# A change to a kernel

A Trainium2 kernel in raw Bass. Each change is traced through the code before it is run; then its result is given, and at the end why.

## The inputs

The reference program's inputs, by name, type and shape:

~~~text
x: float32 [32, 128, 512]
ctx_512: float32 [32, 128, 128]
g_xattn: float32 [1]
g_ffn: float32 [1]
L0_ffn_Wr: float32 [512, 7]
L0_ffn_br: float32 [7]
L0_ffn_gate_bias: float32 [7]
L0_ffn_Wup: float32 [7, 512, 512]
L0_ffn_bup: float32 [7, 512]
L0_ffn_Wgate: float32 [7, 512, 512]
L0_ffn_bgate: float32 [7, 512]
L0_ffn_Wdown: float32 [7, 512, 512]
L0_ffn_bdown: float32 [7, 512]
L0_ffn_Wsu: float32 [512, 512]
L0_ffn_bsu: float32 [512]
L0_ffn_Wsg: float32 [512, 512]
L0_ffn_bsg: float32 [512]
L0_ffn_Wsd: float32 [512, 512]
L0_ffn_bsd: float32 [512]
~~~

## The kernel

This version passes the check below. Parts that the changes do not touch are left out, as marked.

~~~python
import concourse.bass as bass
from concourse import mybir
from contextlib import ExitStack
import numpy as np
F32 = mybir.dt.float32
F16 = mybir.dt.float16
I32 = mybir.dt.int32
ALU = mybir.AluOpType
ACT = mybir.ActivationFunctionType
AX = mybir.AxisListType
P = 128
NB = 32
HID = 512
KT = HID // P
# ... lines 15 to 21 left out
E_R = 7
E_ALL = 8
TT = 256
EPS = 1e-5
WS = 64.0
BIG = 3.0e38
SLOT_TILES = NB * P * 2 // TT + E_R - 1
SH_TILES = NB * P // TT
SH_A = SH_TILES // 2
N_TILES = SLOT_TILES + SH_TILES
SH_B0 = SH_A + SLOT_TILES
# ... lines 33 to 41 left out
def program(nc, a, out):
    ctx = ExitStack()
    phase = ExitStack()
    with ctx:
        def sb(name, shape, dt, where=ctx):
            return where.enter_context(nc.sbuf_tensor(name, shape, dt))
# ... lines 48 to 50 left out
        xnd = nc.dram_tensor("xnd", (NB * P, 2 * HID), F16, kind="Internal").ap()
        idd = nc.dram_tensor("idd", (R_COLS * P, 1), F32, kind="Internal").ap()
        ysl = nc.dram_tensor("ysl", (SH_B0 * TT, HID), F32, kind="Internal").ap()
        X = sb("X", [P, NB, HID], F32)
        id16 = sb("id16", [P, P], F16)
        id32 = sb("id32", [P, P], F32)
        tri = sb("tri", [P, P], F16)
        one16 = sb("one16", [P, P], F16)
        gts = sb("gts", [P, 2], F32)
        tg = sb("tg", [P, 2], F32)
# ... lines 61 to 67 left out
        wr32 = sb("wr32", [P, KT, E_R], F32)
        wrs = sb("wrs", [P, 2, KT, E_R], F16)
        brb = sb("brb", [P, E_R], F32)
        gbb = sb("gbb", [P, E_R], F32)
        idx = sb("idx", [P, R_COLS], I32)
        pos = sb("pos", [P, NB, 2], I32)
        prb = sb("prb", [P, 2, NB], F32)
        etab = sb("etab", [P, N_TILES], I32)
        chg = sb("chg", [P, N_TILES], I32)
        tok = sb("tok", [P, NB], F32)
        idr = sb("idr", [R_COLS, P], F32)
# ... lines 79 to 84 stand in the diff
        xn32 = sa("xn32", [P, 2, HID], F32)
        qcat = sa("qcat", [P, 2, NH, 4, D], F16)
        kcat = sa("kcat", [P, 4, NKV, 2, 4, D], F16)
        qT = sa("qT", [P, 2, BLK, P], F16)
        kT = sa("kT", [P, 2, NKV, P], F16)
        negm = sa("negm", [P, 2, 2, BLK // 2], F16)
        negT = sa("negT", [BLK, 2, P], F16)
        Pt = sa("Pt", [P, 2, HPU, P], F32)
        Ps = sa("Ps", [P, 2, 2, HPU, P], F16)
        rec = sa("rec", [P, 2, NH // 2], F32)
# ... lines 95 to 118 stand in the diff
        bd = sb("bd", [P, 2, HID], F32)
        xs = sb("xs", [P, 2, 2, 2 * HID], F16)
        xT = sb("xT", [P, 2, 2, KT, TT], F16)
        u32 = sb("u32", [P, 2, KT, TT], F32)
        uhl = sb("uhl", [P, 2, KT, TT], F16)
# ... lines 124 to 135 stand in the diff
                  "xn_ready kh_ready qh_ready k_split v_ready q_split tk_done tq0_done tq1_done kT_ready qT0_ready qT1_ready "
# ... lines 137 to 143 stand in the diff
        neg_in = [sem(f"neg_in{j}") for j in range(2)]
        x_in = [sem(f"x_in{c}") for c in range(XC)]
        c_in = [sem(f"c_in{c}") for c in range(2)]
        w_in = [sem(f"w_in{j}") for j in range(2)]
        w_out = [sem(f"w_out{j}") for j in range(2)]
        x2_out = [sem(f"x2_out{j}") for j in range(4)]
# ... lines 150 to 160 left out
        Mb, Tb = PS[0], PS[1]
        Rb = PS[2]
        Ob = PS[3]
        Rb16 = [Rb[:, j, :].bitcast(F16).rearrange("p (n c) -> p n c", c=P) for j in range(2)]
        Obv = [Ob[:, j, 0:(NH // 2) * (D + 1)].rearrange("p (h c) -> p h c", c=D + 1) for j in range(2)]
        NT = [Ob[0:BLK, j, 384:384 + P // 2].bitcast(F16) for j in range(2)]
        LG = PS[0][:, 0, 0:NB * 8].rearrange("p (b e) -> p b e", e=8)
# ... lines 168 to 193 left out
        def over_tiles(tile):
            first, second = SH_A // 2, SH_B0 // 2
# ... lines 196 to 205 left out
        def _(sp):
# ... lines 207 to 210 left out
            for c in range(XC):
                sp.dma_start(X[:, c * n:(c + 1) * n, :], xv[:, c * n:(c + 1) * n, :]).then_inc(x_in[c], 16)
# ... lines 213 to 215 left out
                if c == 0:
                    load_w(0, 0)
                    load_w(1, 1)
                    sp.dma_start(gts[:, 0:1], a["g_xattn"].unsqueeze(0).to_broadcast([P, 1])).then_inc(S["const_in"], 16)
                    sp.dma_start(gts[:, 1:2], a["g_ffn"].unsqueeze(0).to_broadcast([P, 1])).then_inc(S["const_in"], 16)
                    sp.dma_start(brb[:, :], a["br"].unsqueeze(0).to_broadcast([P, E_R])).then_inc(S["const_in"], 16)
                    sp.dma_start(gbb[:, :], a["gbias"].unsqueeze(0).to_broadcast([P, E_R])).then_inc(S["const_in"], 16)
# ... lines 223 to 227 left out
            def store_w(half, par, last):
                b = number(half, par)
                sp.wait_ge(S["wlo_ready"], b + 1)
                sp.dma_start(wsc[bass.ds(b, 1)].rearrange("o l p r -> (o p) l r"),
                             whl[:, par, :, :, :].rearrange("p l h c -> p l (h c)")).then_inc(w_out[par], 16)
# ... lines 233 to 235 left out
            def body(half, par, quad):
                nx = follow(half, par, quad, 1)
                neg_rows(half, par, 1)
                if not (isinstance(half, int) and number(half, par) == 0):
                    pv = (half - 1, 1) if par == 0 else (half, 0)
                    store_w(*pv, nx is None)
                if nx is not None:
# ... lines 243 to 257 stand in the diff
                return {"cond": sp.value_load(chg[0:1, bass.ds(i, 1)], min_val=0, max_val=1)}
            def load_layer(l, e, par, cond):
                sp.dma_start(wb[:, par, l, :, :, :].rearrange("p k h c -> p k (h c)"),
                             wsc.rearrange("(e k) l p r -> e l p k r", k=KT)[bass.ds(e, 1), l].rearrange("o p k r -> (o p) k r"), **cond).then_inc(wl_in[l][par], 16)
            def load_bias(e, par, cond):
                sp.dma_start(bb[:, par, :, :].rearrange("p l k -> p (l k)"),
                             a["bcol"][bass.ds(e, 1)].rearrange("o p r -> (o p) r"), **cond).then_inc(bi_in[par], 16)
                sp.dma_start(bd[:, par, :], a["bdown"][bass.ds(e, 1), :].to_broadcast([P, HID]), **cond).then_inc(bi_in[par], 16)
            def store_y(i, par):
                sp.wait_ge(S["y_ready"], 2 * i + 2)
                sp.dma_start(ysl[bass.ds(i * TT, TT), :].rearrange("(t p) c -> p t c", p=P), yb[:, par, :, :]).then_inc(y_out[par], 16)
            def load_x(i, par, b):
# ... lines 270 to 282 stand in the diff
                    store_y(2 * h + par, par)
            def turn(i, par, cond2, cond3, xb=None):
                e2 = expert(i + 2)
                k2 = cond2(i + 2)
                if cond3 is not None:
# ... lines 288 to 290 left out
                load_layer(1, e2, par, k2)
                if xb is not None:
                    load_x(i + 2, par, xb)
                if cond3 is not None:
                    sp.wait_ge(S["l1_done"], 2 * i + 4)
                    load_layer(0, e3, 1 - par, k3)
                sp.wait_ge(S["l3_done"], 2 * i + 2)
                load_layer(2, e2, par, k2)
                store_y(i, par)
# ... lines 300 to 305 stand in the diff
            turn(SH_A - 2, 0, yes, yes)
            turn(SH_A - 1, 1, yes, other)
            for par in range(2):
                sp.wait_ge(y_out[par], 16 * (SH_A // 2))
            def early_row(n, par):
                need(sp, S["shared_in"], 2 * n + par - 1)
                sp.dma_start(ys[:, par, :], ysl[bass.ds((2 * n + par) * P, P), :]).then_inc(ys_in[par], 16)
            for par in range(2):
                early_row(0, par)
            first = SH_A // 2
            with sp.Fori(first, first + EARLY // 2 - 1) as h:
                for par in range(2):
                    turn(2 * h + par, par, other, other)
                    early_row(h - first + 1, par)
            with sp.Fori(first + EARLY // 2 - 1, SH_B0 // 2 - 1) as h:
                for par in range(2):
                    turn(2 * h + par, par, other, other)
            turn(SH_B0 - 2, 0, other, other, EARLY)
            turn(SH_B0 - 1, 1, other, None, EARLY + 2)
            def put(n, par):
                sp.wait_ge(added[par], 2 * n + 2)
                sp.dma_start(out[bass.ds(4 * n + 2 * par, 2)].rearrange("b p c -> p b c"), ob[:, 2 * par:2 * par + 2, :]).then_inc(o_out[par], 16)
# ... lines 328 to 342 left out
        def _(g):
            cp = [0]
            def link(ins):
                cp[0] += 1
                ins.then_inc(S["chainp"], 1)
                g.wait_ge(S["chainp"], cp[0])
            g.memset(eps[:, :], EPS).then_inc(S["id_ready"], 1)
            link(g.memset(id32[:, :], 0.0))
            link(g.memset(one16[:, :], 1.0))
            g.affine_select(out=id32[:, :], in_=id32[:, :], compare_op=ALU.not_equal, fill=1.0, base=0,
                            pattern=[[-1, P]], channel_multiplier=1).then_inc(S["id_ready"], 1)
            g.wait_ge(S["id_ready"], 2)
            g.tensor_copy(id16[:, :], id32[:, :]).then_inc(S["id_ready"], 1)
            g.affine_select(out=tri[:, :], in_=one16[:, :], compare_op=ALU.is_gt, fill=0.0, base=0,
                            pattern=[[1, P]], channel_multiplier=-1).then_inc(S["id_ready"], 1)
# ... lines 358 to 364 left out
            g.iota(tok[:, :], pattern=[[P, NB]], base=0, channel_multiplier=1, allow_small_or_imprecise_dtypes=True).then_inc(S["id_ready"], 1)
            g.iota(rev8[:, :], pattern=[[-1, 8]], base=8, channel_multiplier=0, allow_small_or_imprecise_dtypes=True).then_inc(S["id_ready"], 1)
            g.iota(it[:, :], pattern=[[1, SLOT_TILES]], base=0, channel_multiplier=0, allow_small_or_imprecise_dtypes=True).then_inc(S["id_ready"], 1)
            g.memset(etab[:, 0:SH_A], E_R).then_inc(S["idx_ready"], 1)
            g.memset(etab[:, SH_B0:N_TILES], E_R).then_inc(S["idx_ready"], 1)
            link(g.memset(idr[:, :], 0.0))
            g.dma_start(idd.rearrange("(c p) o -> c (p o)", p=P), idr[:, :]).then_inc(S["idz"], 16)
            def split_kq(half, par, quad):
# ... lines 373 to 375 left out
                g.tensor_tensor(kcat[:, quad, :, :, 1, :], cv.unsqueeze(2).to_broadcast([P, NKV, 2, D]),
                                kcat[:, quad, :, :, 0, :], ALU.subtract).then_inc(S["k_split"], 1)
                g.wait_ge(S["qh_ready"], b + 1)
                g.wait_ge(S["xn_ready"], b + 1)
                g.tensor_tensor(qcat[:, par, :, 0, :], xn32[:, par, :].rearrange("p (h d) -> p h d", d=D),
                                qcat[:, par, :, 1, :], ALU.subtract).then_inc(S["q_split"], 1)
            def low_p(half, par, u):
                g.wait_ge(S["exp_done"], 2 * (UNITS * (2 * half + par) + u + 1))
                g.tensor_tensor(Ps[:, u % 2, 1, :, :], Pt[:, u % 2, :, :], Ps[:, u % 2, 0, :, :], ALU.subtract).then_inc(S["plo_g"], 1)
            def residual(half, par):
                b = 2 * half + par
                g.wait_ge(S["att_ready"], 2 * b + 2)
                xv = X[:, bass.ds(b, 1), :].rearrange("p o c -> p (o c)")
                g.tensor_tensor(xv, xv, att[:, par, :], ALU.add).then_inc(S["x1_ready"], 1)
            def weights_lo(half, par):
                b = 2 * half + par
                g.wait_ge(S["whi_ready"], b + 1)
                g.tensor_tensor(whl[:, par, :, 1, :], wst[:, par, :, :], whl[:, par, :, 0, :], ALU.subtract).then_inc(S["wlo_ready"], 1)
# ... lines 394 to 408 left out
            def low2(i):
                for k in range(4):
                    g.wait_ge(S["x2n_ready"], 4 * i + k + 1)
                    g.wait_ge(S["x2h_ready"], 4 * i + k + 1)
                    g.tensor_tensor(xhl[:, k, 1, :], x2n[:, k, :], xhl[:, k, 0, :], ALU.subtract).then_inc(S["x2l_ready"], 1)
            with g.Fori(0, NB // 4) as i:
                low2(i)
            g.wait_ge(S["idz"], 16)
            g.wait_ge(S["rt_pos"], 1)
            g.wait_ge(S["id_ready"], 7)
            def scatter(h, first):
                for j in range(2):
# ... lines 421 to 423 left out
                    g.tensor_copy(sct[:, j, :, :], rpos[:, bass.ds((2 * h + j) * SB, SB), :]).then_inc(S["sct_ready"], 1)
                    g.tensor_copy(stk[:, j, :], tok[:, bass.ds((2 * h + j) * SB, SB)]).then_inc(S["sct_ready"], 1)
# ... lines 426 to 436 left out
            g.dma_start(idr[:, :], idd.rearrange("(c p) o -> c (p o)", p=P)).then_inc(S["id_load"], 16)
            for j in range(4):
                g.wait_ge(x2_out[j], 16 * (NB // 4))
            g.wait_ge(S["phaseC"], 1)
            g.wait_ge(S["idx_ready"], 3)
            def gather(i, par):
                g.wait_ge(S["xt_done"], 2 * i - 2)
                g.nop(nofuse=True)
                g.tensor_copy(ixr[:, par, :], idx[:, bass.ds(2 * (i - SH_A), 2)]).then_inc(S["ix_ready"], 1)
                g.wait_ge(S["ix_ready"], i - SH_A + 1)
                g.nop(nofuse=True)
                for t in range(2):
                    g.indirect_dma_start(out=xs[:, par, t, :], out_offset=None, in_=xnd,
                                         in_offset=bass.IndirectOffsetOnAxis(ap=ixr[:, par, t:t + 1], axis=0)).then_inc(xg_in[par], 16)
# ... lines 451 to 453 left out
            for par in range(2):
                g.wait_ge(y_out[par], 16 * (SH_B0 // 2))
            def fetch(n):
                for par in range(2):
# ... lines 458 to 460 left out
                    g.tensor_copy(ixf[:, 2 * par:2 * par + 2, :], pos[:, bass.ds(4 * n + 2 * par, 2), :]).then_inc(S["ix_ready"], 1)
                    g.wait_ge(S["ix_ready"], SLOT_TILES + 2 * n + par + 1)
                    g.nop(nofuse=True)
                    for k in range(2):
                        for t in range(2):
                            slot = 2 * par + t
                            g.indirect_dma_start(out=yg[:, slot, k, :], out_offset=None, in_=ysl,
                                                 in_offset=bass.IndirectOffsetOnAxis(ap=ixf[:, slot, k:k + 1], axis=0)).then_inc(yg_in[par], 16)
# ... lines 469 to 472 left out
        def _(act):
            act.wait_ge(S["const_in"], 64)
            act.activation(tg[:, :], gts[:, :], ACT.Tanh).then_inc(S["tanh_done"], 1)
            act.wait_ge(S["id_ready"], 1)
# ... lines 477 to 484 left out
            def high(half, par, quad):
# ... lines 486 to 492 left out
                act.activation(qcat[:, par, :, 1:3, :], X[:, bass.ds(b, 1), :].rearrange("p o (h d) -> p (o h) d", d=D).unsqueeze(2).to_broadcast([P, NH, 2, D]),
                               ACT.Identity, bias=ln[:, 1, bass.ds(b, 1)], scale=ln[:, 0, bass.ds(b, 1)]).then_inc(S["qh_ready"], 1)
# ... lines 495 to 498 left out
            def exps(half, par, u):
                n = UNITS * (2 * half + par) + u
                need(act, S["pv_done"], n - 1)
                for odd in range(2):
# ... lines 503 to 505 left out
                    act.activation(Pt[:, u % 2, heads, :].rearrange("p h s -> p (h s)"), Tb[:, odd, :], ACT.Exp, scale=float(D) ** -0.5).then_inc(S["exp_done"], 1)
            def weights_hi(half, par):
                b = 2 * half + par
                act.wait_ge(S["w64_ready"], b + 1)
                if not (isinstance(b, int) and b < 2):
                    act.wait_ge(w_out[par], 16 * half)
# ... lines 512 to 515 left out
            def body(half, par, quad):
# ... lines 517 to 522 left out
                if isinstance(half, int) and (half, par) == ROOTS:
# ... lines 524 to 526 left out
                if after is not None:
# ... lines 528 to 535 left out
            def norm2(i, first):
                for k in range(4):
                    b = 4 * i + k
                    if not first:
                        act.wait_ge(S["t2_done"], b - 3)
                        act.wait_ge(x2_out[k], 16 * i)
                    act.activation(xhl[:, k, 0, :], X[:, bass.ds(b, 1), :].rearrange("p o c -> p (o c)"),
                                   ACT.Identity, bias=ln2[:, 1, bass.ds(b, 1)], scale=ln2[:, 0, bass.ds(b, 1)]).then_inc(S["x2h_ready"], 1)
# ... lines 544 to 552 stand in the diff
                act.activation(xT[:, par, :, :, 0:P], PS[3][:, 0, :].bitcast(F16).rearrange("p (h k c) -> p h k c", h=2, k=KT),
                               ACT.Copy).then_inc(S["xTa_ready"], 1)
            def up_out(i, par, n_loads):
                for hf in range(2):
                    act.wait_ge(S["l1_done"], 2 * i + hf + 1)
# ... lines 558 to 560 left out
                    for m in range(2 * hf, 2 * hf + 2):
                        ins = act.activation(u32[:, par, m, :], PS[0][:, hf, bass.ds((m % 2) * TT, TT)], ACT.Identity,
                                             bias=bb[:, par, 0, m:m + 1], scale=1.0 / WS)
                    ins.then_inc(S["u_ready"], 2 // 2)
            def gate_out(i, par):
                for hf in range(2):
                    act.wait_ge(S["l2_done"], 2 * i + hf + 1)
                    need(act, S["g_ready"], 2 * i - 1 + hf)
                    for m in range(2 * hf, 2 * hf + 2):
                        ins = act.activation(sl[:, m, :], PS[1][:, hf, bass.ds((m % 2) * TT, TT)], ACT.Silu,
                                             bias=bb[:, par, 1, m:m + 1], scale=1.0 / WS)
# ... lines 572 to 577 stand in the diff
                if not last:
                    evac_x(i + 1, 1 - par)
                gate_out(i, par)
                if not last:
                    up_out(i + 1, 1 - par, loads_of(half + par))
            for lo, hi, *of in over_tiles(tile):
                with act.Fori(lo, hi) as h:
# ... lines 585 to 587 left out
        def _(v):
            cv = [0]
            def link(ins):
                cv[0] += 1
                ins.then_inc(S["chain"], 1)
                v.wait_ge(S["chain"], cv[0])
            n = NB // XC
            v.wait_ge(S["wr_in"], 16)
            v.tensor_scalar(wr32[:, :, :], wr32[:, :, :], WS, None, ALU.mult).then_inc(S["wrs_ready"], 1)
# ... lines 597 to 618 left out
            def late_stats1(part):
# ... lines 620 to 623 left out
                if part == 1:
# ... lines 625 to 630 left out
                    v.tensor_tensor(wrs[:, 1, :, :], wr32[:, :, :], wrs[:, 0, :, :], ALU.subtract).then_inc(S["wrs_ready"], 1)
            def norm1(half, par):
                b = 2 * half + par
                need(v, S["q_split"], b - 1)
                v.tensor_scalar(xn32[:, par, :], X[:, bass.ds(b, 1), :].rearrange("p o c -> p (o c)"), ln[:, 0, bass.ds(b, 1)],
                                ln[:, 1, bass.ds(b, 1)], ALU.mult, ALU.add).then_inc(S["xn_ready"], 1)
# ... lines 637 to 644 left out
            def maxes(half, par, u):
# ... lines 646 to 648 left out
                for odd in range(2):
                    v.wait_ge(S["m_done"], 2 * (UNITS * b + u) + odd + 1)
                    v.tensor_reduce(negm[:, u // 2, odd, u % 2 * 4:u % 2 * 4 + 4], Mb[:, odd, :].rearrange("p (j t) -> p j t", t=CTX),
                                    AX.X, ALU.max, negate=True).then_inc(S["max_done"], 1)
# ... lines 653 to 657 left out
            def low_p(half, par, u):
                v.wait_ge(S["exp_done"], 2 * (UNITS * (2 * half + par) + u + 1))
                v.tensor_tensor(Ps[:, u % 2, 1, :, :], Pt[:, u % 2, :, :], Ps[:, u % 2, 0, :, :], ALU.subtract).then_inc(S["plo_v"], 1)
            def normalise(half, par, hf):
                b = 2 * half + par
                v.wait_ge(S["pv_done"], UNITS * b + 2 * hf + 2)
                v.reciprocal(rec[:, hf, :], Obv[hf][:, :, D]).then_inc(S["rec_done"], 1)
                v.wait_ge(S["rec_done"], 4 * b + 2 * hf + 1)
                v.tensor_scalar(rec[:, hf, :], rec[:, hf, :], tg[:, 0:1], None, ALU.mult).then_inc(S["rec_done"], 1)
                v.wait_ge(S["rec_done"], 4 * b + 2 * hf + 2)
                need(v, S["x1_ready"], b - 1)
                v.tensor_tensor(att[:, par, hf * 256:(hf + 1) * 256].rearrange("p (h d) -> p h d", d=D), Obv[hf][:, :, 0:D],
                                rec[:, hf, :].unsqueeze(2).to_broadcast([P, NH // 2, D]), ALU.mult).then_inc(S["att_ready"], 1)
            def stats2(half, par):
                b = 2 * half + par
                v.wait_ge(S["x1_ready"], b + 1)
                v.bn_stats(st2[:, bass.ds(b, 1), :].rearrange("p o c -> p (o c)"),
                           X[:, bass.ds(b, 1), :].rearrange("p o c -> p (o c)")).then_inc(S["st2_ready"], 1)
            def weights64(half, par):
                b = 2 * half + par
                v.wait_ge(w_in[par], 16 * (half + 1))
                v.tensor_scalar(wst[:, par, :, :], wst[:, par, :, :], WS, None, ALU.mult).then_inc(S["w64_ready"], 1)
# ... lines 680 to 728 left out
            def norm2(b, k):
                need(v, S["x2l_ready"], b - 3)
                v.tensor_scalar(x2n[:, k, :], X[:, bass.ds(b, 1), :].rearrange("p o c -> p (o c)"), ln2[:, 0, bass.ds(b, 1)],
                                ln2[:, 1, bass.ds(b, 1)], ALU.mult, ALU.add).then_inc(S["x2n_ready"], 1)
            def evac_x2(b, k):
                v.wait_ge(S["t2_done"], b + 1)
                need(v, S["gate_done"], b - 1)
                v.tensor_copy(xhT[:, k % 2, :, :], Rb16[k % 2]).then_inc(S["x2T_ready"], 1)
# ... lines 737 to 743 left out
            four(0, False)
            with v.Fori(1, NB // 4 - 1) as i:
                four(i, False)
            four(NB // 4 - 1, True)
            def over_b(ap):
# ... lines 749 to 818 stand in the diff
                v.tensor_copy(xT[:, par, :, :, P:TT], PS[3][:, 1, :].bitcast(F16).rearrange("p (h k c) -> p h k c", h=2, k=KT)).then_inc(S["xTv_ready"], 1)
            def split_u(i, par):
                for hf in range(2):
                    ms = slice(2 * hf, 2 * hf + 2)
# ... lines 823 to 826 left out
                    v.tensor_tensor(uhl[:, 1, ms, :], u32[:, par, ms, :], uhl[:, 0, ms, :], ALU.subtract).then_inc(S["ul_ready"], 1)
            def gating(i, par):
                for hf in range(2):
                    ms = slice(2 * hf, 2 * hf + 2)
                    v.wait_ge(S["s_ready"], 2 * i + hf + 1)
                    v.tensor_tensor(g32[:, ms, :], sl[:, ms, :], u32[:, par, ms, :], ALU.mult).then_inc(S["g_ready"], 1)
# ... lines 833 to 836 left out
                    v.tensor_tensor(ghl[:, 1, ms, :], g32[:, ms, :], ghl[:, 0, ms, :], ALU.subtract).then_inc(S["gl_ready"], 1)
            def down_out(i, par, stored):
                for t in range(2):
# ... lines 840 to 842 left out
                    v.scalar_tensor_tensor(out=yb[:, par, t, :], in0=PS[2][:, t, :], scalar=1.0 / WS, in1=bd[:, par, :],
                                           op0=ALU.mult, op1=ALU.add).then_inc(S["y_ready"], 1)
            def add_shared(b, y):
                xv = X[:, bass.ds(b, 1), :].rearrange("p o c -> p (o c)")
                v.scalar_tensor_tensor(out=xv, in0=y, scalar=tg[:, 1:2], in1=xv, op0=ALU.mult, op1=ALU.add).then_inc(S["shared_in"], 1)
            def add_routed(n, par):
                for k in range(2):
                    for t in range(2):
                        b = 4 * n + 2 * par + t
                        slot = 2 * par + t
                        xv = X[:, bass.ds(b, 1), :].rearrange("p o c -> p (o c)")
# ... lines 854 to 858 left out
                        else:
                            v.wait_ge(S["cx"], 4 * n + 2 * par + t + 1)
                            if t == 0:
                                need(v, o_out[par], 16 * n)
# ... lines 863 to 875 stand in the diff
                if not last:
                    split_u(i + 1, 1 - par)
                if early is not None:
# ... lines 879 to 884 stand in the diff
                        add_shared(EARLY + 2 * late + t, yb[:, par, t, :])
                    add_routed(late, 0)
            for par in range(2):
                tile(0, par, 0)
            with v.Fori(1, SH_A // 2 - 1) as h:
                for par in range(2):
                    tile(h, par, h)
            v.wait_ge(S["idT"], 1)
            v.tensor_copy(idx[:, :], PS[2][:, 0, 0:R_COLS]).then_inc(S["idx_ready"], 1)
            for par in range(2):
                tile(SH_A // 2 - 1, par, SH_A // 2 - 1)
            with v.Fori(SH_A // 2, (SH_A + EARLY) // 2) as h:
                for par in range(2):
                    tile(h, par, h, early=2 * h + par - SH_A)
            with v.Fori((SH_A + EARLY) // 2, SH_B0 // 2) as h:
                for par in range(2):
                    tile(h, par, h)
            for par in range(2):
                tile(SH_B0 // 2, par, SH_B0 // 2, late=par)
            with v.Fori(SH_B0 // 2 + 1, N_TILES // 2 - 1) as h:
                for par in range(2):
                    tile(h, par, SH_B0 // 2, late=2 * h + par - SH_B0)
# ... lines 907 to 910 left out
        def _(pe):
            pe.wait_ge(S["id_ready"], 4)
# ... lines 913 to 1008 left out
            def tr_x2(b, k):
                pe.wait_ge(S["x2l_ready"], b + 1)
                need(pe, S["x2T_ready"], b - 1)
                for n in range(2 * KT):
                    ins = pe.transpose(Rb16[k % 2][:, n, :], xhl[:, k, n // KT, (n % KT) * P:(n % KT + 1) * P], id16[:, :])
                ins.then_inc(S["t2_done"], 1)
            def gates(b, k):
                pe.wait_ge(S["x2T_ready"], b + 1)
                terms = [(xh, wh, kt) for xh, wh in ((0, 0), (0, 1), (1, 0)) for kt in range(KT)]
                for n, (xh, wh, kt) in enumerate(terms):
                    ins = pe.matmul(PS[0][:, 0, bass.ds(b * 8, E_R)], xhT[:, k % 2, xh * KT + kt, :], wrs[:, wh, kt, :],
                                    start=(n == 0), stop=(n == len(terms) - 1))
                ins.then_inc(S["gate_done"], 1)
# ... lines 1022 to 1027 left out
                for k in range(4):
                    if not (last and k == 3):
                        tr_x2(4 * i + k + 1, (k + 1) % 4)
                    gates(4 * i + k, k)
            four(0, False)
# ... lines 1033 to 1044 stand in the diff
                    need(pe, S["xTv_ready"] if t else S["xTa_ready"], i)
                    src = PS[3][:, t, :].bitcast(F16).rearrange("p (n c) -> p n c", c=P)
                    for n in range(2 * KT):
                        ins = pe.transpose(src[:, n, :], xs[:, par, t, n * P:(n + 1) * P], id16[:, :])
                    ins.then_inc(S["xt_done"], 1)
            TERMS = [(w, x, k) for w, x in ((0, 0), (0, 1), (1, 0)) for k in range(KT)]
            def feature_layer(l, bank, rhs, i, par, n_loads, free, done):
                pe.wait_ge(wl_in[l][par], 16 * n_loads)
                for hf in range(2):
                    need(pe, free, 2 * i - 1 + hf)
                    for m in range(2 * hf, 2 * hf + 2):
                        for n, (w, x, k) in enumerate(TERMS):
                            ins = pe.matmul(bank[:, hf, (m % 2) * TT:(m % 2 + 1) * TT], wb[:, par, l, k, w, m * P:(m + 1) * P],
                                            rhs(x, k), start=(n == 0), stop=(n == len(TERMS) - 1))
                    ins.then_inc(done, 1)
            def up(i, par, n_loads):
                pe.wait_ge(S["xTa_ready"], i + 1)
                pe.wait_ge(S["xTv_ready"], i + 1)
                feature_layer(0, PS[0], lambda x, k: xT[:, par, x, k, :], i, par, n_loads, S["u_ready"], S["l1_done"])
            def gate_l(i, par, n_loads):
                pe.wait_ge(S["ul_ready"], 2 * i + 2)
                feature_layer(1, PS[1], lambda x, k: uhl[:, x, k, :], i, par, n_loads, S["s_ready"], S["l2_done"])
            def down(i, par, n_loads):
                pe.wait_ge(wl_in[2][par], 16 * n_loads)
                pe.wait_ge(S["gl_ready"], 2 * i + 2)
                for t in range(2):
                    need(pe, S["y_ready"], 2 * i - 1 + t)
                    for n, (w, x, k) in enumerate(TERMS):
                        ins = pe.matmul(PS[2][:, t, :], ghl[:, x, k, t * P:(t + 1) * P], wb[:, par, 2, k, w, :],
# ... lines 1074 to 1079 stand in the diff
                last = isinstance(i, int) and i == N_TILES - 1
                if isinstance(i, int) and i == SH_A - 2:
                    pe.wait_ge(S["id_load"], 16)
                    pe.wait_ge(S["y_ready"], 2 * i)
# ... lines 1084 to 1094 stand in the diff
                    tile(h, 0, *of)
                    tile(h, 1, *of)
def kernel(x, ctx_512, g_xattn, g_ffn, L0_ffn_Wr, L0_ffn_br, L0_ffn_gate_bias, L0_ffn_Wup, L0_ffn_bup, L0_ffn_Wgate,
           L0_ffn_bgate, L0_ffn_Wdown, L0_ffn_bdown, L0_ffn_Wsu, L0_ffn_bsu, L0_ffn_Wsg, L0_ffn_bsg, L0_ffn_Wsd, L0_ffn_bsd):
    import concourse.bacc as _bacc
# ... lines 1100 to 1104 left out
    wall = np.stack([w.reshape(E_ALL * KT, P, HID) for w in layers], axis=2)
    cols = np.stack([joined(L0_ffn_bup, L0_ffn_bsu), joined(L0_ffn_bgate, L0_ffn_bsg)], axis=1)
    bcol = cols.reshape(E_ALL, 2 * KT, P).transpose(0, 2, 1)
# ... lines 1108 to 1121 left out
~~~

## The check

Each version is built for the chip and then run in the instruction-level simulator with its race detector on. The run must end, and the outputs must be finite and agree with the reference within bounds. A version can fail by a data race, a semaphore race, a deadlock, NaN or inf, wrong values, a read of memory that it has not written, or a refusal by the build. The simulator fills memory that was never written with NaN and refuses most reads of bytes that still belong to an earlier tile.

## Change 1, to the kernel above

~~~diff
--- before.py
+++ after.py
@@ -79,6 +79,33 @@
         rpos = sb("rpos", [P, NB, 2], I32)
         sct = sb("sct", [P, 2, SB, 2], I32)
         stk = sb("stk", [P, 2, SB], F32)
+        ixr = sb("ixr", [P, 2, 2], I32)
+        ixf = sb("ixf", [P, 4, 2], I32)
+        msum = sb("msum", [P, NB, 8], F16)
+        mx = sb("mx", [P, NB], F32)
+        rev8 = sb("rev8", [P, 8], F32)
+        sel = sb("sel", [P, 2, NB], F32)
+        ex = sb("ex", [P, 2, NB], F32)
+        e8 = sb("e8", [P, 6, 8], F32)
+        i8 = sb("i8", [P, 2, 8], I32)
+        it = sb("it", [P, SLOT_TILES], F32)
+        ef = sb("ef", [P, 2, SLOT_TILES], F32)
+        with ExitStack() as second:
+            def sm(name, shape, dt):
+                return sb(name, shape, dt, second)
+            x2n = sm("x2n", [P, 4, HID], F32)
+            xhl = sm("xhl", [P, 4, 2, HID], F16)
+            xhT = sm("xhT", [P, 2, 2 * KT, P], F16)
+            gate = sm("gate", [P, NB, 8], F32)
+            bia = sm("bia", [P, NB, 8], F32)
+            oh = sm("oh", [P, 2, NB, 8], F32)
+            r1 = sm("r1", [P, NB, 8], F32)
+            r2 = sm("r2", [P, NB, 8], F32)
+            r3 = sm("r3", [P, NB, 8], F32)
+            rnk = sm("rnk", [P, NB, 8], F32)
+        yg = sb("yg", [P, 4, 2, HID], F32)
+        ys = sb("ys", [P, 2, HID], F32)
+        ob = sb("ob", [P, 4, HID], F32)
         def sa(name, shape, dt):
             return sb(name, shape, dt, phase)
         C = sa("C", [P, NB, NKV * D], F32)
@@ -95,24 +122,6 @@
         att = sa("att", [P, 2, HID], F32)
         wst = sa("wst", [P, 2, 3, HID], F32)
         whl = sa("whl", [P, 2, 3, 2, HID], F16)
-        x2n = sa("x2n", [P, 4, HID], F32)
-        xhl = sa("xhl", [P, 4, 2, HID], F16)
-        xhT = sa("xhT", [P, 2, 2 * KT, P], F16)
-        gate = sa("gate", [P, NB, 8], F32)
-        bia = sa("bia", [P, NB, 8], F32)
-        oh = sa("oh", [P, 2, NB, 8], F32)
-        r1 = sa("r1", [P, NB, 8], F32)
-        r2 = sa("r2", [P, NB, 8], F32)
-        r3 = sa("r3", [P, NB, 8], F32)
-        msum = sa("msum", [P, NB, 8], F16)
-        mx = sa("mx", [P, NB], F32)
-        rev8 = sa("rev8", [P, 8], F32)
-        sel = sa("sel", [P, 2, NB], F32)
-        ex = sa("ex", [P, 2, NB], F32)
-        e8 = sa("e8", [P, 6, 8], F32)
-        i8 = sa("i8", [P, 2, 8], I32)
-        it = sa("it", [P, SLOT_TILES], F32)
-        ef = sa("ef", [P, 2, SLOT_TILES], F32)
         phase.close()
         wb = sb("wb", [P, 2, 3, KT, 2, HID], F16)
         bb = sb("bb", [P, 2, 2, KT], F32)
@@ -124,12 +133,7 @@
         sl = sb("sl", [P, KT, TT], F32)
         g32 = sb("g32", [P, KT, TT], F32)
         ghl = sb("ghl", [P, 2, KT, TT], F16)
-        ixr = sb("ixr", [P, 2, 2], I32)
-        ixf = sb("ixf", [P, 4, 2], I32)
         yb = sb("yb", [P, 2, 2, HID], F32)
-        yg = sb("yg", [P, 4, 2, HID], F32)
-        ys = sb("ys", [P, 2, HID], F32)
-        ob = sb("ob", [P, 4, HID], F32)
         PS = [ctx.enter_context(nc.psum_tensor(f"PS{i}", [P, 2, 512], F32)) for i in range(4)]
         S = {}
         for n in ("const_in wr_in id0 id_ready ones_ready vone tanh_done tg_free var1 std1 ln1_ready chain chainp "
@@ -137,7 +141,7 @@
                   "plo_g plo_v m_done max_done negx_done negT_ready t_done exp_done pv_done att_ready x1_ready rec_done st2_ready "
                   "w64_ready whi_ready wlo_ready "
                   "var2 std2 ln2_ready x2n_ready x2h_ready x2l_ready t2_done x2T_ready gate_done wrs_ready wrh_ready "
-                  "rt_mask rt_cnt rt_sel rt_exp rt_pos rt_etab idz id_scat id_load idT idx_ready phaseC "
+                  "rt_mask rt_cnt rt_sel rt_exp lg_read rnk_read rt_pos rt_etab idz id_scat id_load idT idx_ready phaseC "
                   "xt_done xTa_ready xTv_ready l1_done l2_done l3_done u_ready uh_ready ul_ready s_ready g_ready gh_ready gl_ready y_ready "
                   "ix_ready sct_ready cx shared_in").split():
             S[n] = sem(n)
@@ -243,15 +247,6 @@
                     neg_rows(*nx[:2], 0)
             over_batches(sp, body)
             store_w(NB // 2 - 1, 1, True)
-            with sp.Fori(0, NB // 4) as i:
-                for r in range(4):
-                    sp.wait_ge(S["x2l_ready"], 4 * i + r + 1)
-                    sp.dma_start(xnd[bass.ds((4 * i + r) * P, P), :], xhl[:, r, :, :].rearrange("p h c -> p (h c)")).then_inc(x2_out[r], 16)
-            for j in range(4):
-                sp.wait_ge(x2_out[j], 16 * (NB // 4))
-            sp.wait_ge(S["phaseC"], 1)
-            for par in range(2):
-                sp.wait_ge(w_out[par], 16 * (NB // 2))
             def expert(i):
                 return sp.value_load(etab[0:1, bass.ds(i, 1)], min_val=0, max_val=E_ALL - 1)
             def other(i):
@@ -270,13 +265,30 @@
                 need(sp, S["xt_done"], 2 * i - 2)
                 for t in range(2):
                     sp.dma_start(xs[:, par, t, :], xnd[bass.ds((b + t) * P, P), :]).then_inc(xs_in[par], 16)
+            sp.wait_ge(S["x1_ready"], NB)
+            for par in range(2):
+                sp.wait_ge(w_out[par], 16 * (NB // 2))
             always = {}
+            def first_weights(par):
+                for l in range(3):
+                    load_layer(l, E_R, par, always)
+                    if l == 0:
+                        load_bias(E_R, par, always)
+            first_weights(0)
+            def store_x2(i):
+                for r in range(4):
+                    sp.wait_ge(S["x2l_ready"], 4 * i + r + 1)
+                    sp.dma_start(xnd[bass.ds((4 * i + r) * P, P), :], xhl[:, r, :, :].rearrange("p h c -> p (h c)")).then_inc(x2_out[r], 16)
+            with sp.Fori(0, NB // 4 - 1) as i:
+                store_x2(i)
+            for r in range(4):
+                sp.wait_ge(x2_out[r], 16)
             for i in range(2):
                 load_x(i, i, 2 * i)
-                for l in range(3):
-                    load_layer(l, E_R, i, always)
-                    if l == 0:
-                        load_bias(E_R, i, always)
+            store_x2(NB // 4 - 1)
+            first_weights(1)
+            for j in range(4):
+                sp.wait_ge(x2_out[j], 16 * (NB // 4))
             with sp.Fori(0, SH_A // 2 - 1) as h:
                 for par in range(2):
                     load_x(2 * h + par + 2, par, 4 * h + 2 * par + 4)
@@ -300,6 +312,7 @@
                 load_bias(e2, par, k2)
             def yes(i):
                 return always
+            sp.wait_ge(S["phaseC"], 1)
             e = expert(SH_A)
             sp.wait_ge(S["l1_done"], 2 * SH_A - 2)
             load_layer(0, e, 0, always)
@@ -544,9 +557,6 @@
             norm2(0, True)
             with act.Fori(1, NB // 4) as i:
                 norm2(i, False)
-            act.wait_ge(S["rt_sel"], 1)
-            act.activation(ex[:, :, :], sel[:, :, :], ACT.Exp).then_inc(S["rt_exp"], 1)
-            act.wait_ge(S["phaseC"], 1)
             def evac_x(i, par):
                 act.wait_ge(S["xt_done"], 2 * i + 1)
                 need(act, S["l1_done"], 2 * i - 2)
@@ -572,6 +582,8 @@
                     ins.then_inc(S["s_ready"], 1)
             evac_x(0, 0)
             up_out(0, 0, 1)
+            act.wait_ge(S["rt_sel"], 1)
+            act.activation(ex[:, :, :], sel[:, :, :], ACT.Exp).then_inc(S["rt_exp"], 1)
             def tile(half, par, loads_of, tokens_of):
                 i = 2 * half + par
                 last = isinstance(i, int) and i == N_TILES - 1
@@ -749,70 +761,79 @@
                 return ap.unsqueeze(1).to_broadcast([P, NB, ap.shape[-1]])
             def over_e(ap):
                 return ap.unsqueeze(2).to_broadcast([P, NB, 8])
-            v.wait_ge(S["gate_done"], NB)
-            link(v.memset(gate[:, :, :], 0.0))
-            link(v.memset(bia[:, :, :], -BIG))
-            link(v.scalar_tensor_tensor(out=gate[:, :, 0:E_R], in0=LG[:, :, 0:E_R], scalar=1.0 / WS, in1=over_b(brb[:, :]),
-                                        op0=ALU.mult, op1=ALU.add))
-            link(v.tensor_tensor(bia[:, :, 0:E_R], gate[:, :, 0:E_R], over_b(gbb[:, :]), ALU.add))
-            v.wait_ge(S["id_ready"], 7)
-            for k in range(2):
-                link(v.tensor_reduce(mx[:, :], bia[:, :, :], AX.X, ALU.max))
-                link(v.tensor_tensor(r1[:, :, :], bia[:, :, :], over_e(mx[:, :]), ALU.is_equal))
-                link(v.tensor_tensor(r1[:, :, :], r1[:, :, :], over_b(rev8[:, :]), ALU.mult))
-                link(v.tensor_reduce(mx[:, :], r1[:, :, :], AX.X, ALU.max))
-                link(v.tensor_tensor(oh[:, k, :, :], over_b(rev8[:, :]), over_e(mx[:, :]), ALU.is_equal))
-                if k == 0:
-                    link(v.scalar_tensor_tensor(out=bia[:, :, :], in0=oh[:, 0, :, :], scalar=-BIG, in1=bia[:, :, :], op0=ALU.mult, op1=ALU.add))
-                link(v.tensor_tensor(r2[:, :, :], oh[:, k, :, :], gate[:, :, :], ALU.mult))
-                link(v.tensor_reduce(sel[:, k, :], r2[:, :, :], AX.X, ALU.add))
-            v.tensor_tensor(msum[:, :, :], oh[:, 0, :, :], oh[:, 1, :, :], ALU.add).then_inc(S["rt_mask"], 1)
-            link(v.tensor_tensor(mx[:, :], sel[:, 0, :], sel[:, 1, :], ALU.max))
-            v.tensor_tensor(sel[:, :, :], sel[:, :, :], mx[:, :].unsqueeze(1).to_broadcast([P, 2, NB]), ALU.subtract).then_inc(S["rt_sel"], 1)
-            v.wait_ge(S["rt_exp"], 1)
-            link(v.tensor_tensor(mx[:, :], ex[:, 0, :], ex[:, 1, :], ALU.add))
-            link(v.reciprocal(mx[:, :], mx[:, :]))
-            link(v.tensor_scalar(mx[:, :], mx[:, :], tg[:, 1:2], None, ALU.mult))
-            link(v.tensor_tensor(prb[:, :, :], ex[:, :, :], mx[:, :].unsqueeze(1).to_broadcast([P, 2, NB]), ALU.mult))
-            v.wait_ge(S["rt_cnt"], 2)
-            CNT = PS[1][:, 1, 0:NB * 8].rearrange("p (b e) -> p b e", e=8)
-            RNK = PS[1][:, 0, 0:NB * 8].rearrange("p (b e) -> p b e", e=8)
-            link(v.tensor_copy(r1[:, :, :], CNT))
-            src, dst, s = r1, r2, 1
-            while s < NB:
-                link(v.tensor_copy(dst[:, 0:s, :], src[:, 0:s, :]))
-                link(v.tensor_tensor(dst[:, s:NB, :], src[:, s:NB, :], src[:, 0:NB - s, :], ALU.add))
-                src, dst, s = dst, (r3 if dst is r2 else r2), 2 * s
-            link(v.tensor_scalar(e8[:, 0, :], src[:, NB - 1, :], float(TT - 1), None, ALU.add))
-            link(v.tensor_copy(i8[:, 0, :], e8[:, 0, :]))
-            link(v.tensor_scalar(i8[:, 1, :], i8[:, 0, :], TT.bit_length() - 1, None, ALU.logical_shift_right))
-            link(v.tensor_copy(e8[:, 1, :], i8[:, 1, :]))
-            ends, nxt, s = 1, 2, 1
-            while s < 8:
-                link(v.tensor_copy(e8[:, nxt, 0:s], e8[:, ends, 0:s]))
-                link(v.tensor_tensor(e8[:, nxt, s:8], e8[:, ends, s:8], e8[:, ends, 0:8 - s], ALU.add))
-                ends, nxt, s = nxt, nxt + 1, 2 * s
-            link(v.tensor_tensor(e8[:, 5, :], e8[:, ends, :], e8[:, 1, :], ALU.subtract))
-            link(v.tensor_scalar(e8[:, 5, :], e8[:, 5, :], float(TT), None, ALU.mult))
-            tot = dst
-            link(v.tensor_tensor(tot[:, :, :], src[:, :, :], r1[:, :, :], ALU.subtract))
-            link(v.tensor_tensor(tot[:, :, :], tot[:, :, :], over_b(e8[:, 5, :]), ALU.add))
-            link(v.tensor_tensor(tot[:, :, :], tot[:, :, :], RNK, ALU.add))
-            for k in range(2):
-                link(v.tensor_tensor(r1[:, :, :], tot[:, :, :], oh[:, k, :, :], ALU.mult))
-                link(v.tensor_reduce(sel[:, k, :], r1[:, :, :], AX.X, ALU.add))
-            v.tensor_copy(rpos[:, :, :].rearrange("p b k -> p k b"), sel[:, :, :]).then_inc(S["rt_pos"], 1)
-            link(v.tensor_scalar(sel[:, :, :], sel[:, :, :], float(SH_A * TT), None, ALU.add))
-            link(v.tensor_copy(pos[:, :, :].rearrange("p b k -> p k b"), sel[:, :, :]))
-            link(v.memset(ef[:, 0, :], 0.0))
-            for e in range(E_R):
-                link(v.scalar_tensor_tensor(out=ef[:, (e + 1) % 2, :], in0=it[:, :], scalar=e8[:, ends, e:e + 1],
-                                            in1=ef[:, e % 2, :], op0=ALU.is_ge, op1=ALU.add))
-            link(v.tensor_scalar(ef[:, 0, :], ef[:, E_R % 2, :], float(E_R - 1), None, ALU.min))
-            link(v.tensor_copy(etab[:, SH_A:SH_B0], ef[:, 0, :]))
-            v.wait_ge(S["idx_ready"], 2)
-            link(v.tensor_tensor(chg[:, 2:N_TILES], etab[:, 2:N_TILES], etab[:, 0:N_TILES - 2], ALU.not_equal))
-            v.memset(mx[:, :], 0.0).then_inc(S["phaseC"], 1)
+            def logits():
+                link(v.memset(gate[:, :, :], 0.0))
+                link(v.memset(bia[:, :, :], -BIG))
+                v.wait_ge(S["gate_done"], NB)
+                v.scalar_tensor_tensor(out=gate[:, :, 0:E_R], in0=LG[:, :, 0:E_R], scalar=1.0 / WS, in1=over_b(brb[:, :]),
+                                            op0=ALU.mult, op1=ALU.add).then_inc(S["lg_read"], 1)
+                v.wait_ge(S["lg_read"], 1)
+                link(v.tensor_tensor(bia[:, :, 0:E_R], gate[:, :, 0:E_R], over_b(gbb[:, :]), ALU.add))
+            def choose():
+                v.wait_ge(S["id_ready"], 7)
+                for k in range(2):
+                    link(v.tensor_reduce(mx[:, :], bia[:, :, :], AX.X, ALU.max))
+                    link(v.tensor_tensor(r1[:, :, :], bia[:, :, :], over_e(mx[:, :]), ALU.is_equal))
+                    link(v.tensor_tensor(r1[:, :, :], r1[:, :, :], over_b(rev8[:, :]), ALU.mult))
+                    link(v.tensor_reduce(mx[:, :], r1[:, :, :], AX.X, ALU.max))
+                    link(v.tensor_tensor(oh[:, k, :, :], over_b(rev8[:, :]), over_e(mx[:, :]), ALU.is_equal))
+                    if k == 0:
+                        link(v.scalar_tensor_tensor(out=bia[:, :, :], in0=oh[:, 0, :, :], scalar=-BIG, in1=bia[:, :, :], op0=ALU.mult, op1=ALU.add))
+                    link(v.tensor_tensor(r2[:, :, :], oh[:, k, :, :], gate[:, :, :], ALU.mult))
+                    link(v.tensor_reduce(sel[:, k, :], r2[:, :, :], AX.X, ALU.add))
+                v.tensor_tensor(msum[:, :, :], oh[:, 0, :, :], oh[:, 1, :, :], ALU.add).then_inc(S["rt_mask"], 1)
+                link(v.tensor_tensor(mx[:, :], sel[:, 0, :], sel[:, 1, :], ALU.max))
+                v.tensor_tensor(sel[:, :, :], sel[:, :, :], mx[:, :].unsqueeze(1).to_broadcast([P, 2, NB]), ALU.subtract).then_inc(S["rt_sel"], 1)
+            def place():
+                v.wait_ge(S["rt_exp"], 1)
+                v.wait_ge(S["rt_cnt"], 2)
+                CNT = PS[2][:, 1, 0:NB * 8].rearrange("p (b e) -> p b e", e=8)
+                RNK = PS[2][:, 0, 0:NB * 8].rearrange("p (b e) -> p b e", e=8)
+                link(v.tensor_copy(r1[:, :, :], CNT))
+                v.tensor_copy(rnk[:, :, :], RNK).then_inc(S["rnk_read"], 1)
+                v.wait_ge(S["rnk_read"], 1)
+                src, dst, s = r1, r2, 1
+                while s < NB:
+                    link(v.tensor_copy(dst[:, 0:s, :], src[:, 0:s, :]))
+                    link(v.tensor_tensor(dst[:, s:NB, :], src[:, s:NB, :], src[:, 0:NB - s, :], ALU.add))
+                    src, dst, s = dst, (r3 if dst is r2 else r2), 2 * s
+                link(v.tensor_scalar(e8[:, 0, :], src[:, NB - 1, :], float(TT - 1), None, ALU.add))
+                link(v.tensor_copy(i8[:, 0, :], e8[:, 0, :]))
+                link(v.tensor_scalar(i8[:, 1, :], i8[:, 0, :], TT.bit_length() - 1, None, ALU.logical_shift_right))
+                link(v.tensor_copy(e8[:, 1, :], i8[:, 1, :]))
+                ends, nxt, s = 1, 2, 1
+                while s < 8:
+                    link(v.tensor_copy(e8[:, nxt, 0:s], e8[:, ends, 0:s]))
+                    link(v.tensor_tensor(e8[:, nxt, s:8], e8[:, ends, s:8], e8[:, ends, 0:8 - s], ALU.add))
+                    ends, nxt, s = nxt, nxt + 1, 2 * s
+                link(v.tensor_tensor(e8[:, 5, :], e8[:, ends, :], e8[:, 1, :], ALU.subtract))
+                link(v.tensor_scalar(e8[:, 5, :], e8[:, 5, :], float(TT), None, ALU.mult))
+                tot = dst
+                link(v.tensor_tensor(tot[:, :, :], src[:, :, :], r1[:, :, :], ALU.subtract))
+                link(v.tensor_tensor(tot[:, :, :], tot[:, :, :], over_b(e8[:, 5, :]), ALU.add))
+                link(v.tensor_tensor(tot[:, :, :], tot[:, :, :], rnk[:, :, :], ALU.add))
+                for k in range(2):
+                    link(v.tensor_tensor(r1[:, :, :], tot[:, :, :], oh[:, k, :, :], ALU.mult))
+                    link(v.tensor_reduce(sel[:, k, :], r1[:, :, :], AX.X, ALU.add))
+                v.tensor_copy(rpos[:, :, :].rearrange("p b k -> p k b"), sel[:, :, :]).then_inc(S["rt_pos"], 1)
+                return ends
+            def tables(ends):
+                v.wait_ge(S["rt_exp"], 1)
+                link(v.tensor_tensor(mx[:, :], ex[:, 0, :], ex[:, 1, :], ALU.add))
+                link(v.reciprocal(mx[:, :], mx[:, :]))
+                link(v.tensor_scalar(mx[:, :], mx[:, :], tg[:, 1:2], None, ALU.mult))
+                link(v.tensor_tensor(prb[:, :, :], ex[:, :, :], mx[:, :].unsqueeze(1).to_broadcast([P, 2, NB]), ALU.mult))
+                link(v.tensor_scalar(sel[:, :, :], sel[:, :, :], float(SH_A * TT), None, ALU.add))
+                link(v.tensor_copy(pos[:, :, :].rearrange("p b k -> p k b"), sel[:, :, :]))
+                link(v.memset(ef[:, 0, :], 0.0))
+                for e in range(E_R):
+                    link(v.scalar_tensor_tensor(out=ef[:, (e + 1) % 2, :], in0=it[:, :], scalar=e8[:, ends, e:e + 1],
+                                                in1=ef[:, e % 2, :], op0=ALU.is_ge, op1=ALU.add))
+                link(v.tensor_scalar(ef[:, 0, :], ef[:, E_R % 2, :], float(E_R - 1), None, ALU.min))
+                link(v.tensor_copy(etab[:, SH_A:SH_B0], ef[:, 0, :]))
+                v.wait_ge(S["idx_ready"], 2)
+                link(v.tensor_tensor(chg[:, 2:N_TILES], etab[:, 2:N_TILES], etab[:, 0:N_TILES - 2], ALU.not_equal))
+                v.memset(mx[:, :], 0.0).then_inc(S["phaseC"], 1)
             def evac_x(i, par):
                 v.wait_ge(S["xt_done"], 2 * i + 2)
                 need(v, S["l1_done"], 2 * i - 2)
@@ -863,13 +884,18 @@
                             res, done = ob[:, slot, :], added[par]
                         v.scalar_tensor_tensor(out=res, in0=yg[:, slot, k, :], scalar=prb[:, k, bass.ds(b, 1)], in1=xv,
                                                op0=ALU.mult, op1=ALU.add).then_inc(done, 1)
+            logits()
             evac_x(0, 0)
+            choose()
             split_u(0, 0)
             def tile(half, par, stored, early=None, late=None):
                 i = 2 * half + par
                 last = isinstance(i, int) and i == N_TILES - 1
+                first = isinstance(i, int) and i == 0
                 if not last:
                     evac_x(i + 1, 1 - par)
+                if first:
+                    ends = place()
                 gating(i, par)
                 if late is not None and not (isinstance(late, int) and late == 0):
                     add_routed(late - 1, 1)
@@ -879,6 +905,8 @@
                     v.wait_ge(ys_in[par], 16 * (half - SH_A // 2 + 1))
                     add_shared(early, ys[:, par, :])
                 down_out(i, par, stored)
+                if first:
+                    tables(ends)
                 if late is not None:
                     for t in range(2):
                         v.wait_ge(S["y_ready"], 2 * i + t + 1)
@@ -1033,12 +1061,14 @@
             with pe.Fori(1, NB // 4 - 1) as i:
                 four(i, False)
             four(NB // 4 - 1, True)
-            pe.wait_ge(S["rt_mask"], 1)
             pe.wait_ge(S["exp_done"], 2 * UNITS * NB)
-            mv = msum[:, :, :].rearrange("p b e -> p (b e)")
-            pe.matmul(PS[1][:, 0, 0:NB * 8], tri[:, :], mv, start=True, stop=True).then_inc(S["rt_cnt"], 1)
-            pe.matmul(PS[1][:, 1, 0:NB * 8], one16[:, :], mv, start=True, stop=True).then_inc(S["rt_cnt"], 1)
-            pe.wait_ge(S["phaseC"], 1)
+            pe.wait_ge(S["att_ready"], 2 * NB)
+            def ranks():
+                pe.wait_ge(S["rt_mask"], 1)
+                pe.wait_ge(S["x2T_ready"], NB)
+                mv = msum[:, :, :].rearrange("p b e -> p (b e)")
+                pe.matmul(PS[2][:, 0, 0:NB * 8], tri[:, :], mv, start=True, stop=True).then_inc(S["rt_cnt"], 1)
+                pe.matmul(PS[2][:, 1, 0:NB * 8], one16[:, :], mv, start=True, stop=True).then_inc(S["rt_cnt"], 1)
             def tr_x(i, par, come):
                 pe.wait_ge(come[0][par], come[1])
                 for t in range(2):
@@ -1074,6 +1104,7 @@
                                         start=(n == 0), stop=(n == len(TERMS) - 1))
                     ins.then_inc(S["l3_done"], 1)
             tr_x(0, 0, tokens(0))
+            pe.wait_ge(S["lg_read"], 1)
             up(0, 0, 1)
             def tile(half, par, loads_of, tokens_of):
                 i = 2 * half + par
@@ -1084,11 +1115,15 @@
                     pe.transpose(PS[2][:, 0, 0:R_COLS], idr[:, :], id32[0:R_COLS, 0:R_COLS]).then_inc(S["idT"], 1)
                 if not last:
                     tr_x(i + 1, 1 - par, tokens_of(half + par))
+                if isinstance(i, int) and i == 0:
+                    ranks()
                 gate_l(i, par, loads_of(half))
                 if not last:
                     up(i + 1, 1 - par, loads_of(half + par))
                 if isinstance(i, int) and i == SH_A - 2:
                     pe.wait_ge(S["idx_ready"], 3)
+                if isinstance(i, int) and i == 0:
+                    pe.wait_ge(S["rnk_read"], 1)
                 down(i, par, loads_of(half))
             for lo, hi, *of in over_tiles(tile):
                 with pe.Fori(lo, hi) as h:
~~~

### Trace

1. The diff in order.
   - SBUF: `ixr`, `ixf`, `msum`…`ef` become permanent. `x2n`…`rnk` go into a `second` stack that closes before `yg`, `ys`, `ob` and `phase` are allocated.
   - Semaphores `lg_read` and `rnk_read` are new.
   - SP drops the x2 stores and the `phaseC` wait from before the loads. It now waits `x1_ready` NB and `w_out`, runs `first_weights(0)`, seven `store_x2`, two `load_x`, the last store, then `first_weights(1)`. `phaseC` is waited before `expert(SH_A)`.
   - ACT: the exp moves after `up_out(0)`, and the `phaseC` wait goes.
   - DVE: routing splits into `logits`, `choose`, `place`, `tables`. Counts move from PS[1] to PS[2], and `rnk` is new.
   - PE: `ranks` moves into tile 0. New waits are `att_ready` 2*NB, `x2T_ready` NB, `lg_read` and `rnk_read`; `phaseC` goes.

2. Layout. `second` per partition: x2n 8192 + xhl 8192 + xhT 4096 + gate 1024 + bia 1024 + oh 2048 + r1, r2, r3, rnk 4096 = 28672. yg 16384 + ys 4096 + ob 8192 = 28672, an exact overlay. So `wb` and its neighbours overlay only `phase` tensors. The space after `phase` keeps its size except for about 1.9 KB of small tensors that are now permanent. The named late tensors come to 102,464 (wb 49152, yb/xs/xT/u32 8192 each, uhl/sl/g32/ghl/bd 4096 each, bb 64), plus 28,672 and X 65,536, or 196,672. About 6 KB of printed small ones and a few unprinted ones stay below the roughly 208 KiB that the Trainium skill gives on the SBUF page. The total cannot be formed exactly.

3. Are the overlay's later tenants late enough? `ys` is written by `early_row` after `y_out` 16*(SH_A//2). That follows all of tiles 0..7, so it follows every `gates` read of xhT. `yg` is written after `y_out` 16*(SH_B0//2), and xhl's DMA reads are covered because g waits `x2_out`. `ob` is written by DVE tens of tiles after `place`, whose reads were linked. No conflict.

4. `first_weights(0)` writes wb over C, xn32 and qcat, bb over negm, and bd over negT and Pt. SP waits `x1_ready` 32. That is posted by `residual`, the reader of att, behind att_ready, pv_done and exp_done, which cover Ps, Pt, qT, kT and negT. For wst and whl, `w_out` 16*16 covers the DMA reads, and those follow `wlo_ready`, which follows the reads of wst. The x2 phase uses none of the `sa` tensors. All expert rows of `wsc` are complete through the same `w_out`. Closed by `sp.wait_ge(S["x1_ready"], NB)` and the two `w_out` waits.

5. Early `load_x` of xnd blocks 0..3 while later stores run: is `x2_out[r] >= 16` exact? Store i+1 of slot r waits `x2l_ready`, which needs `x2h_ready`, and that act is behind `x2_out[k]` 16*(i+1). So each slot has one DMA in flight, and increments of two stores cannot mix. 16 means store 0 has landed. The remaining stores write other rows. `norm2(7)` on ACT needs `x2_out` 112, met by stores 0..6 from the Fori of 7 trips. SP then issues store 7 after the loads, whose `xt_done` needs are -2 and 0. Loads of block 4 onward come after `x2_out` 128. Clean.

6. PSUM. PS[3]: `tr_x(0)` follows `att_ready` 64, so the DVE reads of Ob are done. PS[0]: `up(0)` follows `lg_read` 1, which the logits read itself posts. Bank 1 of Mb was read before max_done, hence before exp_done 2*UNITS*NB. PS[1]: `gate_l(0)` follows that same exp_done. PS[2]: `ranks` follows `x2T_ready` 32, the last read of Rb16. `down(0)` follows `rnk_read` 1, and the CNT copy was linked before it. `place` reads after `rt_cnt` 2, so no PE write shares its bank. The PSUM page asks for a guard per bank, and each bank has one.

7. Deadlock walk.
   - DVE: `logits` (gate_done 32), `evac_x(0)` (xt_done 2), `choose`, `split_u(0)`, `evac_x(1)` (xt_done 4), `place` (rt_exp, rt_cnt), `gating(0)`, `split_u(1)`, `down_out(0)`, `tables`.
   - PE: `tr_x(0)`, lg_read, `up(0)`, `tr_x(1)`, `ranks` (rt_mask), `gate_l(0)` (ul_ready 2), `up(1)`, rnk_read, `down(0)`.
   - ACT: `evac_x(0)`, `up_out(0)`, exp (rt_sel), `evac_x(1)`, `gate_out(0)`, `up_out(1)`.

   `split_u(0)` needs u_ready, which ACT posts before its rt_sel wait. `evac_x(1)` on DVE needs `tr_x(1)`, which stands before `ranks`. `up(1)` needs xTa_ready 2, which follows exp, and rt_sel was posted by `choose`. `gating(0)` needs `gate_l(0)`, which needs `split_u(0)` and stands behind `ranks`, whose rt_mask was posted by `choose`. No cycle.

8. Does PE call tile 0 with a Python int, so that `ranks` is emitted? The body of `over_tiles` is left out. The passed `tile` is called there, and `i == SH_A - 2` already relies on static calls. DVE also has static tiles 0 and 1. Nothing printed says otherwise, so this stays unseen.

9. Values. sel is read by the exp; `place` overwrites it only after `rt_exp` 1. mx is rewritten in `tables`, after `rt_exp` and thus after the sel subtraction that read it. The gate RAW closes with `v.wait_ge(S["lg_read"], 1)`. rnk copied from RNK is added in place of RNK, the same fp32. `tables` adds SH_A*TT to the sel left by `place`, as before. rpos is not touched while g scatters. prb is used only by `add_routed`. `it` and `rev8` are covered by id_ready 7 in `choose`. `ends` is returned within the same static tile.

10. `phaseC` removed from PE, ACT and early SP: what rested on it? etab is read from `expert(SH_A)` on and chg by `other`, both after SP's own wait. idx is gathered behind g's wait. idr is transposed at tile 6 behind id_load 16 and y_ready 12, and g reaches the scatter from `rt_pos` in tile 0. tri and one16 come with id_ready 4. `tables` waits idx_ready 2, which g posted at the start. `down(0)` on PS[2] is step 6.

11. Weighing: no printed line leaves an unordered access or a wait cycle. The riskiest new access is the wb load over the attention buffers while the x2 phase runs, closed by the `x1_ready` NB and `w_out` waits. Next is `down(0)` over the rank bank, closed by `rnk_read`. The remaining doubts are the unprinted `over_tiles` and the exact space total. The forecast is a pass.

Verdict before the run: it passes the check (chance of passing: 84 in 100).

### Result

The version passed the check.

## Why change 1 passed

A near version failed with a data race:

~~~text
RaceCondition: Single-core race (core 0)
WRITE(sel) without proper synchronization with prior op READ(sel) which is Activation instruction #715, but this WRITE is only synchronized with Activation instructions through #714.
Prior Instruction I-2698 : ACT Activation wait:S[rt_sel]>=1 out=[dt.float32@ex_set:[[64, 128], [1, 64]]] in=[dt.float32@sel_set:[[64, 128], [1, 64]], 0, 1, 0] func=ActivationFunctionType.Exp  update:S[rt_exp]++1
Current Instruction I-4287 : DVE TensorReduce wait:S[chain]>=78 out=[dt.float32@sel_set:[[64, 128], [1, 32]]] in=[dt.float32@r1_set:[[256, 128], [8, 32], [1, 8]]] op=AluOpType.add axis=AxisListType.X  update:S[chain]++1
~~~

From that version to this one:

~~~diff
--- before.py
+++ after.py
@@ -786,4 +786,5 @@
                 v.tensor_tensor(sel[:, :, :], sel[:, :, :], mx[:, :].unsqueeze(1).to_broadcast([P, 2, NB]), ALU.subtract).then_inc(S["rt_sel"], 1)
             def place():
+                v.wait_ge(S["rt_exp"], 1)
                 v.wait_ge(S["rt_cnt"], 2)
                 CNT = PS[2][:, 1, 0:NB * 8].rearrange("p (b e) -> p b e", e=8)
~~~

The easiest place to break is `sel`. ACT reads it in `act.activation(ex[:, :, :], sel[:, :, :], ACT.Exp)`, now issued after `up_out(0, 0, 1)`. DVE rewrites it near the end of `place()` with `v.tensor_reduce(sel[:, k, :], r1[:, :, :], AX.X, ALU.add)`. `v.wait_ge(S["rt_cnt"], 2)` orders PE's count matmuls. They depend on `rt_mask`, not on the exp. `evac_x(1)` waits only `xt_done` and an `l1_done` need of 0, and PE posts those behind ACT work issued before the exp, so it adds no order with the exp either. The one line that orders the pair is `v.wait_ge(S["rt_exp"], 1)` at the head of `place()`.

The near version lacks just that line. The message names the pair: ACT I-2698, the exp reading `sel` (Activation #715), and DVE I-4287, a TensorReduce writing `sel`, synchronized only through #714. Number 714 is likely the last `up_out(0)` activation, reached through the u wait of `split_u(0)`. The same wait in `tables()` comes after the write, so it is too late. Before the change, `v.wait_ge(S["rt_exp"], 1)` stood ahead of the probability arithmetic, which preceded the reduction. The rule, from the message: a write must be synchronized with the prior read on the other engine. The Trainium skill's overview likewise says engines synchronize only through semaphores.

On a chip. No chip run of this version is shown, and a pass in the simulator leaves that open.

The trace in hindsight. The forecast was right. Step 9 decided it: "`place` overwrites it only after `rt_exp` 1", exactly the wait whose absence fails the near version. Step 11 ranked the `wb` load over the attention buffers as riskiest, and that access is closed by the lines quoted in step 4. The recounts hold: 28672 on both sides of the overlay, 102,464 and 196,672 bytes, 7 store trips, `x2_out` 112 and 128, `y_ready` 12. Step 8 rested on the left-out body of `over_tiles`, and step 2 on unprinted tensors. The pass settles that the space suffices and that the ranks are computed in time.

To carry over. When one block that waited on another engine is split and its arithmetic is postponed, check every buffer that engine still reads: unless another wait already orders it behind that read, the first overwrite in the part that stays early needs that wait, and a later copy of it is too late.
